# A change to a kernel

A Trainium2 kernel in raw Bass. Each change is traced through the code before it is run; then its result is given, and at the end why.

## The inputs

The reference program's inputs, by name, type and shape:

~~~text
x: float32 [4, 128, 512]
ctx_768: float32 [4, 2048, 384]
mask_BxS_bf1: bool [4, 128]
mask_BxS2_bf1: bool [4, 2048]
L0_xattn_Wq: float32 [512, 128]
L0_xattn_Wk: float32 [384, 128]
L0_xattn_Wv: float32 [384, 512]
L0_xattn_W_film_in: float32 [512, 1024]
L0_xattn_b_film_in: float32 [1024]
L0_xattn_W_film_out: float32 [512, 1024]
L0_xattn_b_film_out: float32 [1024]
L0_xattn_g_norm_in: float32 [512]
L0_xattn_b_norm_in: float32 [512]
L0_xattn_g_norm_out: float32 [512]
L0_xattn_b_norm_out: float32 [512]
L0_xattn_g_ffn: float32 [512]
L0_xattn_b_ffn: float32 [512]
L0_xattn_W1: float32 [512, 2048]
L0_xattn_b1: float32 [2048]
L0_xattn_W2: float32 [2048, 512]
L0_xattn_b2: float32 [512]
L0_xattn_log_dt: float32 [512]
L0_xattn_A_re: float32 [512, 64]
L0_xattn_A_im: float32 [512, 64]
L0_xattn_C_re: float32 [512, 64]
L0_xattn_C_im: float32 [512, 64]
L0_xattn_D_skip: float32 [512]
L0_xattn_mod_gate: float32 []
L0_attn_Wq: float32 [512, 512]
L0_attn_Wk: float32 [512, 512]
L0_attn_Wv: float32 [512, 512]
L0_attn_Wo: float32 [512, 512]
L0_ffn_gate_w: float32 [16, 512]
L0_ffn_w1: float32 [16, 512, 1024]
L0_ffn_w2: float32 [16, 1024, 512]
~~~

## The kernel

This version passes the check below. Parts that the changes do not touch are left out, as marked.

~~~python
import math
from contextlib import ExitStack
import numpy as np
import concourse.bass as bass
from concourse import mybir
P = 128
B, T, D = 4, 128, 512
G, DV = 2048, 384
XH, DH = 4, 32
TOPK = 32
NCH = 32
NST = 64
HID = 4 * D
NH = 16
E, F, CAP = 16, 1024, 80
KD = D // P
KV = DV // P
GC, GT = G // 512, G // P
NT = B * XH
LA, LB = 8, 16
SCALE = 1.0 / math.sqrt(DH)
EPS = 1e-5
MASKED = -1.0e30
TAKEN = -3.0e38
ROUND = float(1.5 * 2 ** 23)
TWO_PI = 6.283185
NSLOT = E * CAP
NROW = NSLOT + 2 * B * T
NXC = NSLOT // P
NPAIR, ROWS, TAIL = E // 2, 64, CAP - 64
FIRST = 2 * CAP + TAIL
XCH = [1] + [min((2 * CAP * (m + 1) + TAIL - 1) // P + 1, NXC) for m in range(1, NPAIR)] + [NXC]
GRP = [3 + 3 * m + XCH[m] - XCH[0] for m in range(NPAIR + 1)]
UP = [max(2 * m - 1, 0) for m in range(NPAIR)]
DOWN = [min(2 * m + 2, 2 * NPAIR - 1) for m in range(NPAIR)]
NPH, NSC = NT // 2, 5
VECS = ("b2", "g_out", "b_out")
PROJ = [("v", 0), ("v", 1), ("v", 2), ("q", 0), ("k", 0), ("v", 3)] + [(a, u) for u in range(1, 4) for a in "qk"]
PROJ_BANK = [6, 7, 6, 7, 6, 7, 6, 7, 6, 7, 6, 7]
CONST = {}
# ... lines 41 to 46 left out
NCONST = _at
NEAR = CONST["fxa"][0]
def shape_constants():
    c = np.zeros((P, NCONST), np.float32)
    def put(name, a):
        at, w = CONST[name]
        c[:, at:at + w] = a
# ... lines 54 to 85 left out
def sums_until(i):
    return 3 * (i // XH) + max(i % XH, 1)
def build(nc, I, out, xrows, yrows, kdram):
    fp32, bf16, u32, u8 = mybir.dt.float32, mybir.dt.bfloat16, mybir.dt.uint32, mybir.dt.uint8
    ALU, ACT, AX = mybir.AluOpType, mybir.ActivationFunctionType, mybir.AxisListType
    ctx = ExitStack()
    with ctx:
        def sb(name, shape, dt=fp32):
            return ctx.enter_context(nc.sbuf_tensor(name, shape, dt))
        class Sems(dict):
            def __missing__(self, name):
                self[name] = ctx.enter_context(nc.semaphore(name))
                return self[name]
        S_ = Sems()
        X = sb("X", [P, B, D])
        XT = sb("XT", [P, B, D])
        TT = sb("TT", [P, KD, D])
        QT = sb("QT", [P, B * T])
        CST = sb("CST", [P, NCONST])
        KA = sb("KA", [P, D])
        KP = sb("KP", [P, D])
        KB = sb("KB", [P, D])
        WQ = sb("WQ", [P, KD, P])
        WK = sb("WK", [P, KV, P])
        CCT = sb("CCT", [P, KV, B * T])
        CC = sb("CC", [P, DV])
        MU8 = sb("MU8", [P, G], u8)
        MROW = sb("MROW", [P, G], bf16)
        ONEB = sb("ONEB", [P, P], bf16)
        V32 = sb("V32", [P, 4, TOPK])
        FL = sb("FL", [P, 4])
        FQ = sb("FQ", [32, 4])
        SELB = sb("SELB", [P, B], bf16)
        FT = sb("FT", [32, 32])
        FTT = sb("FTT", [32, 32])
        FM = sb("FM", [1, 1], u32)
        EV = sb("EV", [P, TOPK])
        SM = sb("SM", [P, 4, 4])
        BN = sb("BN", [P, B, 6])
        MV = sb("MV", [P, B, 2])
        VE = sb("VE", [P, B])
        RS = sb("RS", [P, B])
        TM8 = sb("TM8", [P, B], u8)
        TM = sb("TM", [P, B])
        MG = sb("MG", [P, 1])
        DSK = sb("DSK", [P, KD])
        B1 = sb("B1", [P, HID // P])
        GFF = sb("GFF", [P, KD])
        BFF = sb("BFF", [P, KD])
# ... lines 135 to 138 left out
        PR = sb("PR", [P, B, E])
# ... lines 140 to 142 left out
        OH = sb("OH", [P, B, 2, E])
        PICK = sb("PICK", [P, B, E], bf16)
        TRIB = sb("TRIB", [P, P], bf16)
        RT = sb("RT", [P, B, E])
        RF = sb("RF", [P, B, E])
        R2 = sb("R2", [P, B, 2])
        SL = sb("SL", [P, B, 2])
        SLU = sb("SLU", [P, B, 2], u32)
        WT2 = sb("WT2", [P, B, 2])
        WS = sb("WS", [P, B, 4])
        EV3 = sb("EV3", [P, 1])
        GWT = sb("GWT", [P, KD, E])
        SCU = sb("SCU", [P, B, 2], u32)
        SC2 = sb("SC2", [P, B, 2])
        OKW = sb("OKW", [P, B, 2])
        LW = sb("LW", [P, B, 2])
        LS = sb("LS", [P, B, 2])
        IDB = sb("IDB", [P, P], bf16)
        CMB = sb("CMB", [P, P], bf16)
        WM = sb("WM", [P, 4, B])
        AR_W = 37888
        AR = sb("AR", [P, AR_W])
        def at(off, *shape):
            n = int(np.prod(shape))
            assert off + n <= AR_W
            v = AR[:, off:off + n]
            if len(shape) == 2:
                v = v.rearrange("p (a b) -> p a b", b=shape[1])
            elif len(shape) == 3:
                v = v.rearrange("p (a b c) -> p a b c", b=shape[1], c=shape[2])
            return v
        CTX = at(0, GT, DV)
        CXT = [at(6144, KV, 512), at(7680, KV, 512), at(0, KV, 512), at(1536, KV, 512)]
        KT = [at(9216, G), at(11264, G)]
        SC = [at(13312 + 2048 * n, G) for n in range(NSC)]
        W = [at(23552, G), X[:, :, :].rearrange("p b d -> p (b d)")]
        DS = TT[:, :, :].rearrange("p k d -> p (k d)")
        AT = at(25600, GT, P)
        XW = at(25600, G)
        ABC = at(25600, 4, D)
        SA = [at(31744 + 512 * n, D) for n in range(4)] + [CCT[:, n, :] for n in range(3)] \
            + [TT[:, n, :] for n in range(3)] + [at(31744 + 512 * n, D) for n in range(2)]
        ZT = at(27648, LB, P)
        MGN = at(29696, LB, P)
        PM = at(31744, P, LA)
        PW = at(32768, P, LA)
        AL, UT, A1, A2 = (at(33792 + 512 * n, D) for n in range(4))
        ZA = at(35840, P, LA)
        MA = at(36864, P, LA)
        KRAW = QT[:, :].rearrange("p (a b) -> p a b", b=P)
        KTD, DTE, RDEN = KA, KA, KP
        CAND = [KA[:, n * 256:(n + 1) * 256].rearrange("p (a b) -> p a b", b=8) for n in range(2)]
        RD = KP[:, :].rearrange("p (a b) -> p a b", b=LB)
        GRPS = P // 16
        GD = KB[:, :]
        WV = at(11264, KV, D)
        WFI = [at(6144 + 2 * D * k, 2 * D) for k in range(KD)]
        WFO = [at(o, 2 * D) for o in (19456, 20480, 13312, 14336)]
        G_IN, B_IN = at(10240, D), at(10752, D)
        BFI, BFO = at(29696, 2, D), at(30720, 2, D)
        CTT, XL = at(15360, KD, B * T), at(17408, B, D)
        U, US = [at(35840 + 512 * n, D) for n in range(4)], at(35328, D)
        GEL = at(0, HID // P, B * T)
        VEC = {n: at(11264 + 512 * k, D) for k, n in enumerate(VECS)}
        W1 = at(21504, KD, HID)
        W2 = at(29696, HID // P, D)
        WTR = at(21504, 4, KD, D)
        QA, KS, VA = at(29696, KD, B * T), at(31744, KD, B * T), at(33792, B, D)
        PB = at(35840, 4, B * T)
        PBT = at(13824, 4, B * T)
        ARC, AO = at(9728, B * T), at(19456, KD, B * T)
        ZRO = at(5632, D)
        XG = at(15872, NXC, D)
        XET = at(8192, KD, NSLOT + TAIL)
        EW = [at(0, 2, KD * F), at(29696, 2, KD * F), at(21504, 2, KD * F)]
        EW1 = [w.rearrange("p a (k n) -> p a k n", k=KD) for w in EW]
        EW2 = [w.rearrange("p a (k n) -> p a k n", k=F // P) for w in EW]
        GA = at(15872, B, 2, D)
        H, HTL = CCT[:, 0:2, :].rearrange("p a b -> p (a b)"), CCT[:, 2, :]
        HT = TT[:, 0:2, :].rearrange("p a (b c) -> p (a b) c", c=P)
        HTT = TT[:, 2, :].rearrange("p (a b) -> p a b", b=P)
        YT = [TT[:, 3, 0:256], TT[:, 3, 256:512]]
        Y = [XT[:, 0, :], XT[:, 1, :]]
        OWM, OWT = XT[:, 2, :], [XT[:, 3, :], KA[:, :]]
        OHF = at(13824, B, FIRST)
        OHM = KP[:, :].rearrange("p (a b) -> p a b", b=P)
        OHT = [v[:, :].rearrange("p (a b) -> p a b", b=P) for v in (KB, QT)]
        def c(name, rows=P):
            o, w = CONST[name]
            return CST[0:rows, o:o + w]
        ident = c("ident")
        PS = ctx.enter_context(nc.psum_tensor("PS", [P, 8, 512], fp32))
        block = ctx.enter_context(nc.Block())
        class Chain:
            def __init__(self, eng, name):
                self.eng, self.sem, self.n = eng, S_[name], 0
            def __call__(self, ins):
                self.n += 1
                ins.then_inc(self.sem, 1)
                self.eng.wait_ge(self.sem, self.n)
        @block.sync
        def _(eng):
            def load(dst, src, sem):
                eng.dma_start(dst, src).then_inc(S_[sem], 16)
            ctxv = I["ctx"].rearrange("b (j p) d -> b p j d", p=P)
            cxtv = I["ctxT"].rearrange("b (j p) g -> b p j g", p=P)
            def load_ctxT(n):
                b, k = divmod(n, GC)
                load(CXT[n if n < 4 else n % 2], cxtv[b, :, :, k * 512:k * 512 + 512],
                     f"ld_cxt{n if n < 4 else n % 2}")
            def load_ctx(b):
                for k in range(GC):
                    load(CTX[:, 4 * k:4 * k + 4, :], ctxv[b, :, 4 * k:4 * k + 4, :], f"ld_ctx{k}")
# ... lines 256 to 333 left out
            def load_half(s):
                for x in range(2):
                    if s in UP:
                        load(EW1[s % 3][:, x, :, :], w1v[2 * UP.index(s) + x], f"ld_e{s % 3}")
                    else:
                        load(EW2[s % 3][:, x, :, :], w2v[2 * DOWN.index(s) + x], f"ld_e{s % 3}")
# ... lines 340 to 348 left out
            for h in range(NXC // 2):
                lo = max(2 * h, 1)
                load(XG[:, lo:2 * h + 2, :], xgv[:, lo:2 * h + 2, :], f"ld_xg{h}")
            for s in range(3, 2 * NPAIR):
                if s - 3 in UP:
                    eng.wait_ge(S_["m1_ps"], UP.index(s - 3) + 1)
                else:
                    eng.wait_ge(S_["m2_ps"], DOWN.index(s - 3) + 1)
                load_half(s)
            for b in range(B):
# ... lines 359 to 362 left out
        def _(eng):
            link = Chain(eng, "pool_chain")
            def rstd(n, lo=0, hi=B):
                eng.wait_ge(S_["var"], n)
                eng.tensor_tensor(RS[:, lo:hi], VE[:, lo:hi], c("mhalf")[:, lo:hi], ALU.pow).then_inc(S_["rstd"], 1)
            def add_head(i):
# ... lines 369 to 372 left out
                if h == 1:
                    if b:
                        eng.wait_ge(S_["at_ps"], 4 * b)
                    else:
                        eng.wait_ge(S_["q_ps"], 2)
                    for half in (slice(0, G // 2), slice(G // 2, G)):
                        last = eng.tensor_tensor(DS[:, half], W[0][:, half], W[1][:, half], ALU.add)
                    last.then_inc(S_["added"], 1)
                else:
                    eng.wait_ge(S_["added"], sums_until(i) - 1)
                    for half in (slice(0, G // 2), slice(G // 2, G)):
                        last = eng.tensor_tensor(DS[:, half], DS[:, half], W[i % 2][:, half], ALU.add)
                    last.then_inc(S_["added"], 1)
            def fractions(q):
                eng.wait_ge(S_["whole"], q + 1)
                eng.tensor_tensor(ZA, ZA, MA, ALU.subtract).then_inc(S_["frac"], 1)
                for half in (slice(0, LB // 2), slice(LB // 2, LB)):
                    last = eng.tensor_tensor(ZT[:, half, :], ZT[:, half, :], MGN[:, half, :], ALU.subtract)
                last.then_inc(S_["frac"], 1)
            def magnitudes(q):
                eng.wait_ge(S_["trig"], 2 * q + 1)
                eng.tensor_tensor(PM, ZA, MA, ALU.mult).then_inc(S_["pm"], 1)
                eng.wait_ge(S_["pm"], q + 1)
                for lo, hi in ((0, NST), (NST, 0)):
                    eng.dma_start(PW[hi:hi + NST], PM[lo:lo + NST]).then_inc(S_["swap"], 16)
                eng.wait_ge(S_["trig"], 2 * q + 2)
                eng.tensor_tensor(ZT[:, 0:LB // 2, :], ZT[:, 0:LB // 2, :], MGN[:, 0:LB // 2, :], ALU.mult)
                eng.tensor_tensor(ZT[:, LB // 2:LB, :], ZT[:, LB // 2:LB, :], MGN[:, LB // 2:LB, :], ALU.mult)\
                   .then_inc(S_["steps"], 1)
            def powers(q):
                eng.wait_ge(S_["swap"], 32 * (q + 1))
                a1, a2 = (v[:, q * P:(q + 1) * P].unsqueeze(2).broadcast_to([P, P, LA]) for v in (A1, A2))
                link(eng.tensor_tensor(PM, PM, a1, ALU.mult))
                link(eng.tensor_tensor(PW, PW, a2, ALU.mult))
                eng.tensor_tensor(PM, PM, PW, ALU.subtract).then_inc(S_["powers"], 1)
            def gains(b):
                eng.wait_ge(S_["xn"], b + 1)
                link(eng.tensor_tensor(XL[:, b, :], XL[:, b, :], G_IN, ALU.mult))
                eng.tensor_tensor(XL[:, b, :], XL[:, b, :], B_IN, ALU.add).then_inc(S_["xlg"], 1)
# ... lines 412 to 482 left out
                rstd(8 + 2 * b, b, b + 1)
                rstd(9 + 2 * b, b, b + 1)
            for b in range(B):
                rstd(16 + b, b, b + 1)
            eng.wait_ge(S_["st_zero"], 16)
            eng.wait_ge(S_["slots"], 1)
            for b in range(B):
                for k in range(2):
                    eng.indirect_dma_start(xrows, bass.IndirectOffsetOnAxis(ap=SCU[:, b, k:k + 1], axis=0),
                                           XL[:, b, :], None).then_inc(S_["st_x"], 16)
            eng.wait_ge(S_["gslots"], 1)
            eng.wait_ge(S_["xg_ps"], NXC - 1)
            eng.wait_ge(S_["st_y0"], 16 * 6 * (NPAIR // 2))
            eng.wait_ge(S_["st_y1"], 16 * 6 * (NPAIR // 2 - 1))
            for b in range(B):
                for k in range(2):
                    eng.indirect_dma_start(GA[:, b, k, :], None, yrows, bass.IndirectOffsetOnAxis(
                        ap=SLU[:, b, k:k + 1], axis=0)).then_inc(S_[f"ld_g{b}"], 16)
        @block.scalar
        def _(eng):
            link = Chain(eng, "act_chain")
            def columns(b, bank, ps, done):
                eng.wait_ge(S_[ps], b + 1)
                eng.activation(TT[:, :, b * T:(b + 1) * T], PS[:, bank, :].rearrange("p (a b) -> p a b", b=T),
                               ACT.Copy).then_inc(S_[done], 1)
            def context_keys(b, chunks):
                for k in chunks:
                    n = GC * b + k
                    eng.wait_ge(S_["kt_ps"], n + 1)
                    if k == 0 and b >= 2:
                        eng.wait_ge(S_["s_ps"], 2 * GC * (b - 1))
                    eng.activation(KT[b % 2][:, k * 512:(k + 1) * 512], PS[:, 4 + n % 2, :], ACT.Copy)\
                       .then_inc(S_["kt_sb"], 1)
            def scores(m, chunks):
                for k in chunks:
                    n = GC * m + k
                    eng.wait_ge(S_["s_ps"], n + 1)
                    for j in range(2):
                        i = 2 * m + j
                        if k == 0 and i >= NSC:
                            eng.wait_ge(S_["masked"], i - NSC + 1)
                        eng.activation(SC[i % NSC][:, k * 512:(k + 1) * 512], PS[:, 2 * (k % 2) + j, :], ACT.Copy)\
                           .then_inc(S_["s_sb"], 1)
            def exponentials(m):
                eng.wait_ge(S_["topk"], m + 1)
                pair = [(i, V32[:, i % 4, :], SM[:, i % 4, :]) for i in (2 * m, 2 * m + 1)]
                for i, v, a in pair:
                    link(eng.activation(a[:, 0:1], v[:, 0:1], ACT.Copy, scale=-SCALE))
                for i, v, a in pair:
                    link(eng.activation(EV[:, :], v, ACT.Exp, bias=a[:, 0:1], scale=SCALE, accum_out=a[:, 1:2]))
# ... lines 533 to 541 left out
            def attended_rows(b, part):
                for k in part:
                    eng.wait_ge(S_["at_ps"], 4 * b + k + 1)
                    if b and k == 0:
                        eng.wait_ge(S_["cc_ps"], b)
                    eng.activation(AT[:, 4 * k:4 * k + 4, :], PS[:, 5 + k % 2, :]
                                   .rearrange("p (a b) -> p a b", b=P), ACT.Copy).then_inc(S_["at_sb"], 1)
            def attended(b):
                eng.wait_ge(S_["cc_ps"], b + 1)
                eng.activation(CC[:, :], PS[:, 6, 0:DV], ACT.Copy, scale=TM[:, b:b + 1]).then_inc(S_["cc_sb"], 1)
                eng.wait_ge(S_["cct_ps"], b + 1)
                eng.activation(CCT[:, :, b * T:(b + 1) * T], PS[:, 6, 0:DV].rearrange("p (a b) -> p a b", b=P),
                               ACT.Copy).then_inc(S_["cct_sb"], 1)
            def lag_turns(q):
                ut = UT[:, q * P:(q + 1) * P]
                if q:
                    eng.wait_ge(S_["g_ps"], q)
                for k in range(LA):
                    eng.activation(ZA[:, :, k], ut, ACT.Identity, bias=c("off1"), scale=float(LB * k))
            def step_turns(q):
                ut = UT[:, q * P:(q + 1) * P]
                for k in range(LB):
                    last = eng.activation(ZT[:, k, :], ut, ACT.Identity, bias=c("off1"), scale=float(k))
                last.then_inc(S_["turn"], 1)
            def powers(q):
                al = AL[:, q * P:(q + 1) * P]
                eng.wait_ge(S_["frac"], 2 * q + 2)
                link(eng.activation(ZA, ZA, ACT.Sin, scale=TWO_PI))
                link(eng.activation(ZT, ZT, ACT.Sin, scale=TWO_PI))
                eng.preload_act_table_set("natural_log_exp_and_others")
                for k in range(LA):
                    last = eng.activation(MA[:, :, k], al, ACT.Exp, scale=float(LB * k))
                last.then_inc(S_["trig"], 1)
                for k in range(LB):
                    last = eng.activation(MGN[:, k, :], al, ACT.Exp, scale=float(k))
                last.then_inc(S_["trig"], 1)
            def text_columns(b, bank):
                eng.wait_ge(S_["tr_ps"], b + 1)
                eng.activation(TT[:, :, b * T:(b + 1) * T], PS[:, bank, :].rearrange("p (a b) -> p a b", b=T),
                               ACT.Copy).then_inc(S_["tr_sb"], 1)
            eng.wait_ge(S_["ld_x"], 16)
            eng.dma_start(DTE[:, :], I["log_dt"].partition_broadcast(P)).then_inc(S_["ld_dt"], 16)
# ... lines 584 to 591 left out
            eng.wait_ge(S_["q_ps"], 1)
            eng.activation(QT[:, 0:T], PS[:, 6, 0:T], ACT.Copy).then_inc(S_["q_sb"], 1)
            eng.wait_ge(S_["ut"], 1)
            lag_turns(0)
# ... lines 596 to 606 left out
            for m in range(NPH + 1):
# ... lines 608 to 628 left out
                else:
# ... lines 630 to 636 left out
                    if m == 0:
                        for b in range(1, B):
                            text_columns(b, (5, 7)[b % 2])
                        eng.wait_ge(S_["q_ps"], 2)
                        eng.activation(QT[:, T:B * T], PS[:, 6, T:B * T], ACT.Copy).then_inc(S_["q_sb"], 1)
                    if m == 2:
                        eng.wait_ge(S_["ld_small"], 16 * 7)
                        link(eng.activation(TM[:, :], TM8[:, :], ACT.Copy))
                    if 2 <= q < 4:
                        attended(q - 2)
# ... lines 647 to 650 left out
            for k in range(KD):
                eng.wait_ge(S_["ct_ps"], k + 1)
                eng.activation(CTT[:, k, 0:3 * T], PS[:, k, 0:3 * T], ACT.Copy, scale=MG[:, 0:1])\
                   .then_inc(S_["ct_sb"], 1)
            eng.wait_ge(S_["ld_bf"], 32)
            for v in (BFI, BFO):
                eng.activation(v[:, 0, :], v[:, 0, :], ACT.Identity, bias=c("one"), scale=MG[:, 0:1])\
                   .then_inc(S_["gate"], 1)
                eng.activation(v[:, 1, :], v[:, 1, :], ACT.Copy, scale=MG[:, 0:1]).then_inc(S_["gate"], 1)
            attended_rows(3, range(4))
            attended(3)
            eng.wait_ge(S_["kt2_ps"], 1)
            eng.activation(KTD[:, :], PS[:, 5, :], ACT.Copy).then_inc(S_["ktd"], 1)
            eng.wait_ge(S_["ct_ps"], KD + 1)
            eng.activation(CTT[:, :, 3 * T:B * T], PS[:, 0, :].rearrange("p (a b) -> p a b", b=T),
                           ACT.Copy, scale=MG[:, 0:1]).then_inc(S_["ct_sb"], 1)
            eng.wait_ge(S_["spec_ps"], 1)
            for dst, bank in ((KA, 4), (KP, 5), (KB, 7)):
                eng.activation(dst[:, :], PS[:, bank, :], ACT.Copy).then_inc(S_["spec"], 1)
            def ffn_columns(b):
                eng.wait_ge(S_["th_ps"], b + 1)
                for k in range(KD):
                    last = eng.activation(TT[:, k, b * T:(b + 1) * T], PS[:, 5, k * P:(k + 1) * P], ACT.Identity,
                                          bias=BFF[:, k:k + 1], scale=GFF[:, k:k + 1])
                last.then_inc(S_["th_sb"], 1)
# ... lines 676 to 684 left out
            def projected(n):
                a, u = PROJ[n]
                dst = {"q": QA, "k": KS, "v": VA}[a]
                eng.wait_ge(S_["qkv_ps"], n + 1)
                eng.activation(dst[:, u, :], PS[:, PROJ_BANK[n], :], ACT.Copy).then_inc(S_["qkv_sb"], 1)
            def exponents(u):
                for j in range(4):
                    eng.wait_ge(S_["a_shift"], 4 * u + j + 1)
                    eng.activation(PB[:, j, :], PB[:, j, :], ACT.Exp, scale=SCALE).then_inc(S_["a_exp"], 1)
            def row_reciprocals(u):
                eng.wait_ge(S_["av_ps"], u + 1)
                if u:
                    eng.wait_ge(S_["ao_sb"], u)
                link(eng.activation(ARC, PS[:, 7, :], ACT.Ln))
                eng.activation(ARC, ARC, ACT.Exp, scale=-1.0).then_inc(S_["a_rec"], 1)
            def weights(u, part):
                for j in part:
                    eng.wait_ge(S_["pt_ps"], 4 * u + j + 1)
                    if u and j == 0:
                        eng.wait_ge(S_["av_ps"], u)
                    eng.activation(PBT[:, j, :], PS[:, 4 + j % 2, :], ACT.Copy).then_inc(S_["pt_sb"], 1)
            for n in range(3):
                projected(n)
# ... lines 708 to 733 left out
            for j in range(2):
                eng.wait_ge(S_["first_ps"], j + 1)
                eng.activation(XET[:, 2 * j:2 * j + 2, 0:FIRST], PS[:, j, 0:2 * FIRST]
                               .rearrange("p (a b) -> p a b", b=FIRST), ACT.Copy).then_inc(S_["first_sb"], 1)
            def pair_gelu(m):
                eng.wait_ge(S_["m1_ps"], m + 1)
                if m:
                    eng.wait_ge(S_["ht_ps"], 3 * m)
                eng.activation(H[:, 0:512], PS[:, 4, :], ACT.Gelu).then_inc(S_["h_sb"], 1)
                eng.activation(H[:, 512:1024], PS[:, 5, :], ACT.Gelu).then_inc(S_["h_sb"], 1)
                eng.activation(HTL, PS[:, 6, :], ACT.Gelu).then_inc(S_["h_sb"], 1)
            pair_gelu(0)
            for m in range(NPAIR):
                if m + 1 < NPAIR:
                    pair_gelu(m + 1)
                y, yt, st = Y[m % 2], YT[m % 2], f"st_y{m % 2}"
                eng.wait_ge(S_["m2_ps"], m + 1)
                if m >= 2:
                    eng.wait_ge(S_[st], 16 * 6 * (m // 2))
                eng.activation(y, PS[:, m % 2, :], ACT.Copy).then_inc(S_["y_sb"], 1)
                eng.activation(yt, PS[:, 2, 0:256], ACT.Copy).then_inc(S_["y_sb"], 1)
                if m + 1 < NPAIR:
                    eng.wait_ge(S_["y_sb"], 2 * (m + 1))
                    for x in range(2):
                        r = (2 * m + x) * CAP
                        eng.dma_start(yrows[r:r + ROWS, :], y[ROWS * x:ROWS * x + ROWS, :]).then_inc(S_[st], 16)
                        for n in range(2):
                            q = ROWS * x + 32 * n
                            eng.dma_start(yrows[r + ROWS:r + CAP, 256 * n:256 * n + 256], yt[q:q + TAIL, :])\
                               .then_inc(S_[st], 16)
        @block.vector
        def _(eng):
            link = Chain(eng, "dve_chain")
            exact_link = Chain(eng, "exact_chain")
            count = [0]
            def stats(src, b):
                count[0] += 1
                link(eng.bn_stats(out=BN[:, b, :], in_=src[:, b, :]))
                link(eng.bn_aggr(out=MV[:, b, :], in_=BN[:, b, :]))
                eng.tensor_scalar(VE[:, b:b + 1], MV[:, b, 1:2], EPS, None, ALU.add).then_inc(S_["var"], 1)
                return count[0]
            def normal(src, b, n, gain=None, bias=None, done=None):
                eng.wait_ge(S_["rstd"], n)
                last = eng.tensor_scalar(XL[:, b, :], src[:, b, :], MV[:, b, 0:1], RS[:, b:b + 1],
                                         ALU.subtract, ALU.mult)
                if gain is not None:
                    link(last)
                    link(eng.tensor_tensor(XL[:, b, :], XL[:, b, :], gain, ALU.mult))
                    last = eng.tensor_tensor(XL[:, b, :], XL[:, b, :], bias, ALU.add)
                if done:
                    last.then_inc(S_[done], 1)
                else:
                    link(last)
            def exact(i):
                s, v = SC[i % NSC], V32[:, i % 4, :]
                n0 = exact_link.n
                for r in range(TOPK // 8):
                    src = s if r == 0 else XW
                    exact_link(eng.max(v[:, 8 * r:8 * r + 8], src))
                    exact_link(eng.match_replace(out=XW, in_to_replace=v[:, 8 * r:8 * r + 8], in_values=src,
                                                 imm_value=TAKEN))
                exact_link(eng.tensor_scalar(XW, XW, TAKEN, None, ALU.is_equal))
                exact_link(eng.tensor_scalar(XW, XW, -TAKEN, TAKEN, ALU.mult, ALU.add))
                exact_link(eng.tensor_tensor(s, s, XW, ALU.add))
                return exact_link.n - n0
            def chunk_maxima(i):
                s, per = SC[i % NSC], 512 * NCH // G
                for k in range(GC):
                    eng.wait_ge(S_["s_sb"], 2 * (GC * (i // 2) + k) + i % 2 + 1)
                    for n in range(per * k, per * (k + 1)):
                        last = eng.max(CAND[0][:, n, :], s[:, n * G // NCH:(n + 1) * G // NCH])
                link(last)
# ... lines 806 to 836 left out
            def masked(i):
                eng.wait_ge(S_["e_done"], i + 1)
                eng.scalar_tensor_tensor(out=W[i % 2], in0=SC[i % NSC], in1=W[i % 2],
                                         scalar=V32[:, i % 4, TOPK - 1:TOPK],
                                         op0=ALU.is_ge, op1=ALU.mult).then_inc(S_["masked"], 1)
            def whole(q):
                eng.wait_ge(S_["turn"], q + 1)
                link(eng.tensor_scalar(MA, ZA, ROUND, -ROUND, ALU.add, ALU.add))
                eng.tensor_scalar(MGN, ZT, ROUND, -ROUND, ALU.add, ALU.add).then_inc(S_["whole"], 1)
            def diagonal(q):
                eng.wait_ge(S_["g_ps"], q + 1)
                m = c("diag").unsqueeze(1).broadcast_to([P, P, 4])
                link(eng.tensor_tensor(GD.rearrange("p (a b) -> p a b", b=4),
                                       PS[:, 7, :].rearrange("p (a b) -> p a b", b=4), m, ALU.mult))
                eng.reduce_sum(RD[:, GRPS * q:GRPS * (q + 1), :],
                               GD.rearrange("p (a b c) -> p a b c", b=LB, c=4), AX.X).then_inc(S_["diag"], 1)
# ... lines 853 to 910 left out
            def modulate(b):
                xl = XL[:, b, :]
                eng.wait_ge(S_["xlg"], b + 1)
                eng.wait_ge(S_["fi_ps"], b + 1)
                link(tt(US, PS[:, 0, :], BFI[:, 0, :], add))
                link(tt(xl, xl, US, mul))
                link(tt(xl, PS[:, 1, :], xl, add))
                tt(xl, xl, BFI[:, 1, :], add).then_inc(S_["x2"], 1)
            def last_powers():
                eng.wait_ge(S_["swap"], 32 * 4)
                a1, a2 = (v[:, 3 * P:4 * P].unsqueeze(2).broadcast_to([P, P, LA]) for v in (A1, A2))
                link(tt(PM, PM, a1, mul))
                link(tt(PW, PW, a2, mul))
                tt(PM, PM, PW, sub).then_inc(S_["powers"], 1)
# ... lines 925 to 964 left out
            def shift(u):
                for j in range(4):
                    n = 4 * u + j
                    s = PS[:, j, :].rearrange("p (a b) -> p a b", b=T)
                    eng.wait_ge(S_["as_ps"], n + 1)
                    link(eng.reduce_max(WM[:, j, :], s, AX.X))
                    if u:
                        eng.wait_ge(S_["pt_ps"], n - 3)
                    tt(PB[:, j, :].rearrange("p (a b) -> p a b", b=T), s,
                       WM[:, j, :].unsqueeze(2).broadcast_to([P, B, T]), sub).then_inc(S_["a_shift"], 1)
# ... lines 975 to 988 left out
            for b in range(B):
# ... lines 990 to 992 left out
                if b >= 2:
                    r = slice(0, 3) if b == 2 else slice(3, B)
                    n = r.stop - r.start
                    link(eng.tensor_copy(I8F[:, r, :], I8[:, r, 0:2]))
# ... lines 997 to 1002 left out
            link(eng.scalar_tensor_tensor(out=RT[:, :, :], in0=PS[:, 6, 0:B * E].rearrange("p (a b) -> p a b", b=E),
                                          scalar=1.0, in1=PICK[:, :, :], op0=add, op1=mul))
            for x, lo, w in ((0, 0, CAP), (1, CAP, CAP), (2, 2 * CAP, TAIL)):
                tt(OHF[:, :, lo:lo + w], c("slot")[:, 1:w + 1].unsqueeze(1).broadcast_to([P, B, w]),
                   RT[:, :, x:x + 1].broadcast_to([P, B, w]), ALU.is_equal).then_inc(S_["ohf"], 1)
            for k in range(2):
                link(tt(RF[:, :, :], RT[:, :, :], OH[:, :, k, :], mul))
                link(eng.reduce_sum(R2[:, :, k], RF[:, :, :], AX.X))
            link(ts(OKW[:, :, :], R2[:, :, :], float(CAP + 1), None, ALU.is_lt))
            spare = c("spare").rearrange("p (a b) -> p a b", b=2)
            link(eng.scalar_tensor_tensor(out=SL[:, :, :], in0=I8F[:, :, :], scalar=float(CAP), in1=R2[:, :, :],
# ... lines 1014 to 1041 left out
            def row_columns(n, g):
                lo = max(n * P, FIRST)
                eng.wait_ge(S_["xg_ps"], n)
                eng.tensor_copy(XET[:, :, lo:(n + 1) * P], PS[:, (3, 7)[g % 2], :]
                                .rearrange("p (a b) -> p a b", b=P)[:, :, lo - n * P:P]).then_inc(S_["tg_sb"], 1)
# ... lines 1047 to 1066 left out
        def _(eng):
            mm = eng.matmul
            def tr(dst, src, rows=P, **kw):
                return eng.transpose(dst, src, c("ident", rows)[:, 0:rows])
            def text_columns(b, bank):
                eng.wait_ge(S_["xt"], b + 1)
                for k in range(KD):
                    last = tr(PS[:, bank, k * P:(k + 1) * P], XT[:, b, k * P:(k + 1) * P])
                last.then_inc(S_["tr_ps"], 1)
            def queries(lo, hi):
                eng.wait_ge(S_["tr_sb"], hi)
                for k in range(KD):
                    last = mm(PS[:, 6, lo * T:hi * T], WQ[:, k, :], TT[:, k, lo * T:hi * T],
                              start=k == 0, stop=k == KD - 1)
                last.then_inc(S_["q_ps"], 1)
            def columns(b, bank, xl, done):
                eng.wait_ge(S_["xl"], xl + b + 1)
                for k in range(KD):
                    last = tr(PS[:, bank, k * P:(k + 1) * P], XL[:, b, k * P:(k + 1) * P])
                last.then_inc(S_[done], 1)
            def context_keys(b, chunks):
                for k in chunks:
                    n = GC * b + k
                    slot = n if n < 4 else n % 2
                    eng.wait_ge(S_[f"ld_cxt{slot}"], 16 * (n // 2 if n >= 4 else 1) if slot < 2 else 16)
                    if n >= 2:
                        eng.wait_ge(S_["kt_sb"], n - 1)
                    for j in range(KV):
                        last = mm(PS[:, 4 + n % 2, :], WK[:, j, :], CXT[slot][:, j, :],
                                  start=j == 0, stop=j == KV - 1)
                    last.then_inc(S_["kt_ps"], 1)
# ... lines 1098 to 1115 left out
            def attended_rows(b, part):
                eng.wait_ge(S_["added"], 3 * (b + 1))
                eng.wait_ge(S_["kt_sb"], GC * min(b + 3, B))
                eng.wait_ge(S_["cct_sb"], b)
                for k in part:
                    if k >= 2:
                        eng.wait_ge(S_["at_sb"], 4 * b + k - 1)
                    for g in range(4):
                        n = 4 * k + g
                        last = tr(PS[:, 5 + k % 2, g * P:(g + 1) * P], DS[:, n * P:(n + 1) * P])
                    last.then_inc(S_["at_ps"], 1)
            def context_rows(b):
                eng.wait_ge(S_["at_sb"], 4 * (b + 1))
                for g in range(GT):
                    if g % 4 == 0:
                        eng.wait_ge(S_[f"ld_ctx{g // 4}"], 16 * (b + 1))
                    last = mm(PS[:, 6, 0:DV], AT[:, g, :], CTX[:, g, :], start=g == 0, stop=g == GT - 1)
                last.then_inc(S_["cc_ps"], 1)
            def attended(b):
                eng.wait_ge(S_["cc_sb"], b + 1)
                for k in range(KV):
                    last = tr(PS[:, 6, k * P:(k + 1) * P], CC[:, k * P:(k + 1) * P])
                last.then_inc(S_["cct_ps"], 1)
            def lags(q):
                eng.wait_ge(S_["powers"], q + 1)
                eng.wait_ge(S_["steps"], q + 1)
                if q:
                    eng.wait_ge(S_["diag"], q)
                for g in range(GRPS):
                    for j in range(4):
                        d = slice(16 * g + 4 * j, 16 * g + 4 * j + 4)
                        last = mm(PS[32 * j:32 * j + 32, 7, 64 * g:64 * g + 64],
                                  PM[:, d, :].rearrange("p m a -> p (m a)"), ZT[:, :, d], start=True, stop=True)
                last.then_inc(S_["g_ps"], 1)
# ... lines 1150 to 1162 left out
            for m in range(NPH + 1):
# ... lines 1164 to 1174 left out
                else:
# ... lines 1176 to 1189 left out
                    if 1 <= q < 4:
                        lags(q - 1)
            def film(b, w, bank, sem):
                for j in range(2):
                    for k in range(KD):
                        last = mm(PS[:, bank + j, :], CTT[:, k, b * T:(b + 1) * T], w[k][:, j * D:(j + 1) * D],
                                  start=k == 0, stop=k == KD - 1)
                last.then_inc(S_[sem], 1)
            def film_in(b):
                if b:
                    eng.wait_ge(S_["x2"], b)
                eng.wait_ge(S_["ct_sb"], KD if b < 1 else KD + 1)
                film(b, WFI, 0, "fi_ps")
            def film_out(b):
                eng.wait_ge(S_["x3"], b)
                film(b, WFO, 6, "fo_ps")
            def transform(b):
                eng.wait_ge(S_["x2"], b + 1)
                eng.wait_ge(S_["yf"], b)
                for n, m in enumerate(("fxa", "fxb")):
                    last = mm(PS[:, 2 + n, :], c(m), XL[:, b, :], start=True, stop=True)
                last.then_inc(S_["xf_ps"], 1)
            def inverse(b):
                eng.wait_ge(S_["yf"], b + 1)
                eng.wait_ge(S_["x3"], b)
                mm(PS[:, 4, :], c("ga"), U[0], start=True, stop=False)
                mm(PS[:, 4, :], c("gb"), U[2], start=False, stop=True).then_inc(S_["y_ps"], 1)
            eng.wait_ge(S_["ld_wv"], 16)
            eng.wait_ge(S_["cct_sb"], 3)
# ... lines 1219 to 1242 left out
            eng.wait_ge(S_["ktd"], 1)
            for m, bank in (("fxa", 4), ("fkp", 5), ("fkb", 7)):
                last = mm(PS[:, bank, :], c(m), KTD[:, :], start=True, stop=True)
            last.then_inc(S_["spec_ps"], 1)
            film_in(1)
# ... lines 1248 to 1260 left out
            def up(f, lo, hi):
                for k in range(KD):
                    last = mm(PS[:, f % 8, lo * T:hi * T], W1[:, k, f * P:(f + 1) * P], TT[:, k, lo * T:hi * T],
                              start=k == 0, stop=k == KD - 1)
                return last
# ... lines 1266 to 1287 left out
            def project(n):
                a, u = PROJ[n]
                if n >= 2:
                    eng.wait_ge(S_["qkv_sb"], n - 1)
                for k in range(KD):
                    if a == "v":
                        last = mm(PS[:, PROJ_BANK[n], :], TT[:, k, u * P:(u + 1) * P], WTR[:, 2, k, :],
                                  start=k == 0, stop=k == KD - 1)
                    else:
                        last = mm(PS[:, PROJ_BANK[n], :], WTR[:, "qk".index(a), k, u * P:(u + 1) * P], TT[:, k, :],
                                  start=k == 0, stop=k == KD - 1)
                last.then_inc(S_["qkv_ps"], 1)
# ... lines 1300 to 1309 left out
            def block_scores(u):
                eng.wait_ge(S_["qkv_sb"], 5 if u == 0 else 6 + 2 * u)
                for j in range(4):
                    if u:
                        eng.wait_ge(S_["a_shift"], 4 * u - 3 + j)
                    mm(PS[:, j, :].rearrange("p (a b) -> p a b", b=T), IDB[:, :],
                       CMB[:, :].unsqueeze(1).broadcast_to([P, B, T]), start=True, stop=False)
                for b in range(B):
                    t = slice(b * T, (b + 1) * T)
                    for j in range(4):
                        r = slice(DH * j, DH * j + DH)
                        last = mm(PS[:, j, t], QA[r, u, t], KS[r, u, t], start=False, stop=b == B - 1)
                        if b == B - 1:
                            last.then_inc(S_["as_ps"], 1)
            def block_transposes(u, part):
                for j in part:
                    n = 4 * u + j
                    eng.wait_ge(S_["a_exp"], n + 1)
                    if n >= 2:
                        eng.wait_ge(S_["pt_sb"], n - 1)
                    for b in range(B):
                        last = tr(PS[:, 4 + j % 2, b * P:(b + 1) * P], PB[:, j, b * T:(b + 1) * T])
                    last.then_inc(S_["pt_ps"], 1)
            def output(b, ks):
                t = slice(b * T, (b + 1) * T)
                if ks[0] == 0:
                    eng.wait_ge(S_["a_shift"], 13 + b)
                for k in ks:
                    last = mm(PS[:, b, :], AO[:, k, t], WTR[:, 3, k, :], start=k == 0, stop=k == KD - 1)
                if ks[-1] == KD - 1:
                    last.then_inc(S_["o_ps"], 1)
            def block_values(u):
# ... lines 1342 to 1345 left out
                for b in range(B):
                    t = slice(b * T, (b + 1) * T)
                    for j in range(4):
                        r, h = slice(DH * j, DH * j + DH), 4 * u + j
                        mm(PS[r, 6, t], VA[:, b, DH * h:DH * h + DH], PBT[:, j, t], start=True, stop=True)
                for j in range(4):
                    r = slice(DH * j, DH * j + DH)
                    last = mm(PS[r, 7, :], c("ones")[:, 0:DH], PBT[:, j, :], start=True, stop=True)
                last.then_inc(S_["av_ps"], 1)
            eng.wait_ge(S_["maskb"], 3)
# ... lines 1356 to 1383 left out
            def gate(b):
                eng.wait_ge(S_["tm_sb"], b + 1)
                for k in range(KD):
                    last = mm(PS[:, 6 + b // 3, b % 3 * E:(b % 3 + 1) * E], TT[:, k, b * T:(b + 1) * T], GWT[:, k, :],
                              start=k == 0, stop=k == KD - 1)
                return last
# ... lines 1390 to 1402 left out
            def row_columns(n, g):
                eng.wait_ge(S_[f"ld_xg{n // 2}"], 16)
                if g >= 2:
                    eng.wait_ge(S_["tg_sb"], g - 1)
                for k in range(KD):
                    last = tr(PS[:, (3, 7)[g % 2], k * P:(k + 1) * P], XG[:, n, k * P:(k + 1) * P])
                last.then_inc(S_["xg_ps"], 1)
            def pair_up(m):
                w, a, s = EW1[UP[m] % 3], 2 * m * CAP, UP[m]
                eng.wait_ge(S_[f"ld_e{s % 3}"], 32 * (s // 3 + 1))
                if m:
                    eng.wait_ge(S_["tg_sb"], GRP[m] - 3)
                    eng.wait_ge(S_["h_sb"], 3 * m)
                else:
                    eng.wait_ge(S_["first_sb"], 2)
                for j in range(2):
                    for k in range(KD):
                        for q in range(4):
                            x, at_ = q // 2, a + CAP * (q // 2) + 32 * (q % 2)
                            mm(PS[32 * q:32 * q + 32, 4 + j, :], XET[:, k, at_:at_ + 32],
                               w[:, x, k, 512 * j:512 * j + 512], start=k == 0, stop=k == KD - 1)
                for k in range(KD):
                    for q in range(4):
                        x, j, at_ = q // 2, q % 2, a + CAP * (q // 2) + ROWS
                        last = mm(PS[32 * q:32 * q + 32, 6, :], XET[:, k, at_:at_ + 32],
                                  w[:, x, k, 512 * j:512 * j + 512], start=k == 0, stop=k == KD - 1)
                last.then_inc(S_["m1_ps"], 1)
            def pair_down(m):
                w, s = EW2[DOWN[m] % 3], DOWN[m]
                eng.wait_ge(S_[f"ld_e{s % 3}"], 32 * (s // 3 + 1))
                eng.wait_ge(S_["tg_sb"], GRP[m + 1])
                if m:
                    eng.wait_ge(S_["y_sb"], 2 * m)
                for f in range(F // P):
                    for q in range(4):
                        mm(PS[32 * q:32 * q + 32, m % 2, :], HT[:, f, 32 * q:32 * q + 32], w[:, q // 2, f, :],
                           start=f == 0, stop=f == F // P - 1)
                for f in range(F // P):
                    for q in range(4):
                        x, n = q // 2, q % 2
                        at_ = ROWS * x + 32 * (f // 4)
                        last = mm(PS[32 * q:32 * q + 32, 2, 0:256], HTT[:, f % 4, at_:at_ + 32],
                                  w[:, x, f, 256 * n:256 * n + 256], start=f == 0, stop=f == F // P - 1)
                last.then_inc(S_["m2_ps"], 1)
            eng.wait_ge(S_["ohf"], 3)
            for j in range(2):
                for x in range(2):
                    k = 2 * j + x
                    for b in range(B):
                        last = mm(PS[:, j, x * FIRST:(x + 1) * FIRST], XL[:, b, k * P:(k + 1) * P], OHF[:, b, :],
                                  start=b == 0, stop=b == B - 1)
                last.then_inc(S_["first_ps"], 1)
            pair_up(0)
            eng.wait_ge(S_["ohl"], 1)
            for n, src in enumerate((OHM, OHT[0], OHT[1])):
                if n == 2:
                    eng.wait_ge(S_["tg_sb"], 1)
                for b in range(B):
                    last = tr(PS[:, (3, 7)[n % 2], b * P:(b + 1) * P], src[:, b, :])
                last.then_inc(S_["ow_ps"], 1)
            for m in range(NPAIR):
                for n in range(XCH[m], XCH[m + 1]):
                    row_columns(n, GRP[m] + n - XCH[m])
                eng.wait_ge(S_["h_sb"], 3 * (m + 1))
                for j in range(3):
                    g = GRP[m + 1] - 3 + j
                    eng.wait_ge(S_["tg_sb"], g - 1)
                    for f in range(4):
                        src = H[:, (4 * j + f) * P:(4 * j + f + 1) * P] if j < 2 else HTL[:, f * P:(f + 1) * P]
                        last = tr(PS[:, (3, 7)[g % 2], f * P:(f + 1) * P], src)
                    last.then_inc(S_["ht_ps"], 1)
                if m + 1 < NPAIR:
                    pair_up(m + 1)
                pair_down(m)
            eng.wait_ge(S_["y_sb"], 2 * NPAIR)
            for b in range(B):
                t, bank = slice(b * T, (b + 1) * T), (4, 5, 3, 7)[b]
                mm(PS[:, bank, :], OWM[:, t], Y[(NPAIR - 1) % 2], start=True, stop=False)
                mm(PS[:, bank, 0:256], OWT[0][:, t], YT[(NPAIR - 1) % 2], start=False, stop=False)
                mm(PS[:, bank, 256:512], OWT[1][:, t], YT[(NPAIR - 1) % 2], start=False, stop=True)\
                    .then_inc(S_["last_ps"], 1)
_ARGS = {"x": "x", "ctx": "ctx_768", "ctxT": "ctx_768", "mask_x": "mask_BxS_bf1", "mask_ctx": "mask_BxS2_bf1",
         "Wq": "L0_xattn_Wq", "Wk": "L0_xattn_Wk", "Wv": "L0_xattn_Wv", "W_film_in": "L0_xattn_W_film_in",
         "b_film_in": "L0_xattn_b_film_in", "W_film_out": "L0_xattn_W_film_out",
         "b_film_out": "L0_xattn_b_film_out", "g_in": "L0_xattn_g_norm_in", "b_in": "L0_xattn_b_norm_in",
         "g_out": "L0_xattn_g_norm_out", "b_out": "L0_xattn_b_norm_out", "g_ffn": "L0_xattn_g_ffn",
         "b_ffn": "L0_xattn_b_ffn", "W1": "L0_xattn_W1", "b1": "L0_xattn_b1", "W2": "L0_xattn_W2",
         "b2": "L0_xattn_b2", "log_dt": "L0_xattn_log_dt", "A_re": "L0_xattn_A_re", "A_im": "L0_xattn_A_im",
         "C_re": "L0_xattn_C_re", "C_im": "L0_xattn_C_im", "D_skip": "L0_xattn_D_skip",
         "mod_gate": "L0_xattn_mod_gate", "Aq": "L0_attn_Wq", "Ak": "L0_attn_Wk", "Av": "L0_attn_Wv",
         "Ao": "L0_attn_Wo", "gate_w": "L0_ffn_gate_w", "w1": "L0_ffn_w1", "w2": "L0_ffn_w2"}
def kernel(**inputs):
    import numpy as _np
    import concourse.bacc as _bacc
    from concourse import mybir as _mybir
    from concourse.bass_utils import run_bass_kernel_spmd as _run
    nc = _bacc.Bacc("TRN2", target_bir_lowering=False, num_devices=1)
    arrays, aps = {}, {}
    for name, arg in _ARGS.items():
# ... lines 1502 to 1514 left out
        aps[name] = nc.dram_tensor(f"in_{name}", a.shape, _mybir.dt.from_np(a.dtype), kind="ExternalInput").ap()
    arrays["in_consts"] = shape_constants()
    aps["consts"] = nc.dram_tensor("in_consts", (P, NCONST), _mybir.dt.float32, kind="ExternalInput").ap()
    out = nc.dram_tensor("out", (B, T, D), _mybir.dt.float32, kind="ExternalOutput").ap()
    xrows = nc.dram_tensor("token_rows", (NROW, D), _mybir.dt.float32, kind="Internal").ap()
    yrows = nc.dram_tensor("expert_rows", (NSLOT - 2 * CAP, D), _mybir.dt.float32, kind="Internal").ap()
    kdram = nc.dram_tensor("s4d_kernel", (D, LA * LB), _mybir.dt.float32, kind="Internal").ap()
    build(nc, aps, out, xrows, yrows, kdram)
    r = _run(nc, [arrays], core_ids=[0])
    return r.results[0]["out"]
~~~

## The check

Each version is built for the chip and then run in the instruction-level simulator with its race detector on. The run must end, and the outputs must be finite and agree with the reference within bounds. A version can fail by a data race, a semaphore race, a deadlock, NaN or inf, wrong values, a read of memory that it has not written, or a refusal by the build. The simulator fills memory that was never written with NaN and refuses most reads of bytes that still belong to an earlier tile.

## Change 1, to the kernel above

~~~diff
--- before.py
+++ after.py
@@ -495,6 +495,8 @@
             eng.wait_ge(S_["st_y0"], 16 * 6 * (NPAIR // 2))
             eng.wait_ge(S_["st_y1"], 16 * 6 * (NPAIR // 2 - 1))
             for b in range(B):
+                if b == B // 2:
+                    eng.wait_ge(S_["m2_ps"], NPAIR)
                 for k in range(2):
                     eng.indirect_dma_start(GA[:, b, k, :], None, yrows, bass.IndirectOffsetOnAxis(
                         ap=SLU[:, b, k:k + 1], axis=0)).then_inc(S_[f"ld_g{b}"], 16)
@@ -747,20 +749,25 @@
                 if m + 1 < NPAIR:
                     pair_gelu(m + 1)
                 y, yt, st = Y[m % 2], YT[m % 2], f"st_y{m % 2}"
-                eng.wait_ge(S_["m2_ps"], m + 1)
+                eng.wait_ge(S_["mt_ps"], m + 1)
                 if m >= 2:
                     eng.wait_ge(S_[st], 16 * 6 * (m // 2))
-                eng.activation(y, PS[:, m % 2, :], ACT.Copy).then_inc(S_["y_sb"], 1)
                 eng.activation(yt, PS[:, 2, 0:256], ACT.Copy).then_inc(S_["y_sb"], 1)
                 if m + 1 < NPAIR:
-                    eng.wait_ge(S_["y_sb"], 2 * (m + 1))
+                    eng.wait_ge(S_["y_sb"], 2 * m + 1)
+                    for x in range(2):
+                        r = (2 * m + x) * CAP + ROWS
+                        for n in range(2):
+                            q = ROWS * x + 32 * n
+                            eng.dma_start(yrows[r:r + TAIL, 256 * n:256 * n + 256], yt[q:q + TAIL, :])\
+                               .then_inc(S_[st], 16)
+                eng.wait_ge(S_["m2_ps"], m + 1)
+                eng.activation(y, PS[:, m % 2, :], ACT.Copy).then_inc(S_["y_sb"], 1)
+                if m + 1 < NPAIR:
+                    eng.wait_ge(S_["y_sb"], 2 * m + 2)
                     for x in range(2):
                         r = (2 * m + x) * CAP
                         eng.dma_start(yrows[r:r + ROWS, :], y[ROWS * x:ROWS * x + ROWS, :]).then_inc(S_[st], 16)
-                        for n in range(2):
-                            q = ROWS * x + 32 * n
-                            eng.dma_start(yrows[r + ROWS:r + CAP, 256 * n:256 * n + 256], yt[q:q + TAIL, :])\
-                               .then_inc(S_[st], 16)
         @block.vector
         def _(eng):
             link = Chain(eng, "dve_chain")
@@ -1435,14 +1442,15 @@
                     eng.wait_ge(S_["y_sb"], 2 * m)
                 for f in range(F // P):
                     for q in range(4):
-                        mm(PS[32 * q:32 * q + 32, m % 2, :], HT[:, f, 32 * q:32 * q + 32], w[:, q // 2, f, :],
-                           start=f == 0, stop=f == F // P - 1)
-                for f in range(F // P):
-                    for q in range(4):
                         x, n = q // 2, q % 2
                         at_ = ROWS * x + 32 * (f // 4)
                         last = mm(PS[32 * q:32 * q + 32, 2, 0:256], HTT[:, f % 4, at_:at_ + 32],
                                   w[:, x, f, 256 * n:256 * n + 256], start=f == 0, stop=f == F // P - 1)
+                last.then_inc(S_["mt_ps"], 1)
+                for f in range(F // P):
+                    for q in range(4):
+                        last = mm(PS[32 * q:32 * q + 32, m % 2, :], HT[:, f, 32 * q:32 * q + 32], w[:, q // 2, f, :],
+                                  start=f == 0, stop=f == F // P - 1)
                 last.then_inc(S_["m2_ps"], 1)
             eng.wait_ge(S_["ohf"], 3)
             for j in range(2):
@@ -1474,12 +1482,15 @@
                 if m + 1 < NPAIR:
                     pair_up(m + 1)
                 pair_down(m)
+            bank = (4, 5, 3, 7)
+            eng.wait_ge(S_["y_sb"], 2 * NPAIR - 1)
+            for b in range(B):
+                for n in range(2):
+                    mm(PS[:, bank[b], 256 * n:256 * n + 256], OWT[n][:, b * T:(b + 1) * T], YT[(NPAIR - 1) % 2],
+                       start=n == 0, stop=False)
             eng.wait_ge(S_["y_sb"], 2 * NPAIR)
             for b in range(B):
-                t, bank = slice(b * T, (b + 1) * T), (4, 5, 3, 7)[b]
-                mm(PS[:, bank, :], OWM[:, t], Y[(NPAIR - 1) % 2], start=True, stop=False)
-                mm(PS[:, bank, 0:256], OWT[0][:, t], YT[(NPAIR - 1) % 2], start=False, stop=False)
-                mm(PS[:, bank, 256:512], OWT[1][:, t], YT[(NPAIR - 1) % 2], start=False, stop=True)\
+                mm(PS[:, bank[b], :], OWM[:, b * T:(b + 1) * T], Y[(NPAIR - 1) % 2], start=False, stop=True)\
                     .then_inc(S_["last_ps"], 1)
 _ARGS = {"x": "x", "ctx": "ctx_768", "ctxT": "ctx_768", "mask_x": "mask_BxS_bf1", "mask_ctx": "mask_BxS2_bf1",
          "Wq": "L0_xattn_Wq", "Wk": "L0_xattn_Wk", "Wv": "L0_xattn_Wv", "W_film_in": "L0_xattn_W_film_in",
~~~

### Trace

**1. Hunks.**
- H1 (GpSimd): adds `wait_ge(S_["m2_ps"], NPAIR)` at `b == 2`, before the gathers into `GA[:, b, k, :]`. Touches GA, yrows, m2_ps.
- H2 (ScalarE): waits on the new `mt_ps`, copies `yt` from bank 2, stores the four tail pieces, then waits on `m2_ps`, copies `y` from bank `m % 2` and stores two main pieces. Touches y_sb, st_y0/1.
- H3 (TensorE `pair_down`): the tail group (bank 2, HTT) runs first and raises `mt_ps`; the main group (bank `m % 2`, HT) runs second and raises `m2_ps`.
- H4 (TensorE end): OWT matmuls go first behind `y_sb >= 15` with `start=n == 0`; the OWM matmul goes last with `start=False`, behind `y_sb >= 16`. Banks 4, 5, 3, 7.

**2. Constants.** NPAIR = 8, CAP = 80, TAIL = 16, NXC = 10, FIRST = 176. XCH = [1,3,4,6,7,8,9,10,10]. GRP[m] = 2 + 3m + XCH[m], so GRP[1] = 8, GRP[7] = 33, GRP[8] = 36. DOWN[7] = 15, so the last pair uses EW[0].

**3. y_sb counts.** For each m, `yt` raises y_sb to 2m+1 and `y` to 2m+2.
- m=0: tail stores wait for 1, main stores for 2. m=3: 7 and 8. m=6: 13 and 14. m=7: no stores, final count 16.
- Only ScalarE increments y_sb, and the next increment is issued after the wait on the same queue. Each value therefore names one copy.
- `pair_down(m)` waits for `2 * m`, which covers both copies of m-1. Bank 2 and bank `m % 2` are free.

**4. Bank overlap in `pair_down`.** ScalarE now reads `PS[:, 2, 0:256]` while TensorE writes bank 0 or 1. The Trainium skill, PSUM — Partial Sum Buffer, says collisions arise within one bank and quadrant and that matmuls complete in program order. These banks differ, and `mt_ps` sits on the last tail matmul. `mt_ps` rises once per pair to 8, and the waits are 1..8.

**5. Stores.** Each pair still has 4 + 2 = 6 DMAs on `st_y{m % 2}`.
- The tail rows are `r:r + TAIL` with r = (2m+x)·80 + 64, the same rows as `r + ROWS:r + CAP`. For m=6, x=1 they are 1104..1119, inside the 1120 rows of yrows.
- The wait `16 * 6 * (m // 2)` comes before `yt` is overwritten and also guards `y`. At m=2 it is 96, the full count of pair 0, with nothing else issued on st_y0. At m=7 it is 288 (pairs 1, 3, 5).
- GpSimd waits for 384 and 288, the final totals.

**6. m2_ps readers.** SyncE reloads an EW slot after `m2_ps >= DOWN.index(s - 3) + 1`. `m2_ps` is still on the last matmul of `pair_down`, after both groups have read `w`.

**7. Does GA overlap something still being read?** GA spans AR 15872..19968. The last pair reads EW[0] (0..8192) and HT, HTT in TT. XG shares offset 15872 and is closed by `xg_ps >= 9`. XET is at 8192 with 4·1296 = 5184 words, ending at 13376. H1 only adds a wait, and value 8 is reached without any gather in the printed lines.

**8. What the gathers now wait on.** st_y0 = 384 needs the main stores of pair 6, which follow `m2_ps >= 7` as before. No order is lost.

**9. Overwriting HT and HTT.** VectorE copies banks 3/7 into HT and HTT for pair m+1 after `ht_ps`. Those transposes follow `pair_down(m)` on TensorE, so both groups of pair m have completed. The copy lines are left out (1047 to 1066) and are unchanged.

**10. Deadlock?**
- ScalarE at m runs `pair_gelu(m + 1)`, needing m1_ps ≥ m+2 and ht_ps ≥ 3(m+1). Both come before `pair_down(m)` on TensorE.
- ScalarE then waits for mt_ps and m2_ps of m. `pair_down(m)` needs only y_sb ≥ 2m, tg_sb and ld_e.
- At the end TensorE waits for 15, raised after mt_ps = 8, and then 16, raised after m2_ps = 8. Both semaphores precede those waits on TensorE. No cycle forms.

**11. H4, are the banks free at y_sb ≥ 15?**
- Banks 4 and 5 were last read by `pair_gelu(7)`. TensorE already waited `h_sb >= 3 * (m + 1)` = 24 at m=7.
- Banks 3 and 7 were last read by VectorE copies counted on tg_sb. `pair_down(7)` waited `tg_sb >= GRP[8]` = 36, which covers groups g = 33, 34, 35.
- ScalarE's concurrent read is bank 1 (7 % 2), none of 4, 5, 3, 7.
- `YT[1]` is complete at y_sb = 15 and `Y[1]` at 16.

**12. Are OWT[0], OWT[1] and OWM written?** They are XT[:,3], KA and XT[:,2], filled from the three `ow_ps` transposes, which GRP[0] = 3 counts as the first tg_sb groups. Their copy lines are left out. `tg_sb >= 36` has passed, and the earlier start only drops one ScalarE copy into XT[:,1], a different row.

**13. Written-bits in H4, bank 4, b=0.** The Trainium skill, PSUM — Partial Sum Buffer, states that a start matmul clears the bits of the whole 2 KiB bank on the quadrants it writes, and that a matmul without start overwrites where the bit is clear and adds where it is set.
- n=0, `start=True`: OWT[0][:, 0:128] gives M = 128, so all four quadrants are cleared over 512 columns, and columns 0..255 are written and set.
- n=1, `start=False`: columns 256..511 have clear bits, so stale data is overwritten and the bits are set.
- OWM, `start=False`: all 512 bits are set, so it adds.
- The sum equals the old OWM·Y plus the two tail halves. That page lists this idiom, start on the first matmul only with disjoint columns.

**14. Does another start intervene?** b = 1, 2, 3 start in banks 5, 3 and 7, and a start clears only its own bank. Four groups stay open in four separate banks. No transpose or start matmul lies between the two loops. Banks 3 and 7 last held fp32 transposes, and the n=0 start resets their bits.

**15. Legality.** Operands, shapes and dtypes are those of the old matmuls: lhsT [128,128], rhs [128,256] or [128,512], output within one bank. One semaphore is added, against the 256 on the core, of which some are reserved. The total cannot be formed from the printed lines, and about a hundred names appear. `last_ps` still rises once per b, on the matmul that finishes the bank.

**16. Weighing.** No count, bank or ordering fault was found. The riskiest new access is the `start=False` write to `PS[:, bank[b], 256:512]` over old contents. It is closed by `start=n == 0` on the preceding matmul in the same bank, given a simulator that follows the written-bits. Next is the early write to banks 3 and 7, closed by `wait_ge(S_["tg_sb"], GRP[m + 1])`. The forecast is a pass.

Verdict before the run: it passes the check (chance of passing: 85 in 100).

### Result

The version passed the check. It also gave the right result on a Trainium2 chip.

## Why change 1 passed

A near version failed with a data race:

~~~text
PsumBankConflict: PSUM bank conflict (core 0): PE WRITE(PS) and the earlier PE WRITE(PS) both use PSUM bank 5, partitions 0-31, and nothing orders them: the earlier instruction is PE instruction #2135 and engine PE is only synchronized with PE instructions through #2101. PSUM collision: two Tensor Engine matmuls from different row tiles (stationary operands at SBUF partitions 32 and 0, tiling mode 32x128) write the same PSUM bank quadrant (partitions 0-127 and 0-127) without ordering. The PE array runs different row tiles of one tiling mode concurrently; on trn2 this is NRT error 1004 (PSUM_COLLISION) at 4 or more fp32 columns per matmul and silently wrong sums at 1-2 columns.
[cut]
~~~

From that version to this one:

~~~diff
--- before.py
+++ after.py
@@ -1485,9 +1485,8 @@
             bank = (4, 5, 3, 7)
             eng.wait_ge(S_["y_sb"], 2 * NPAIR - 1)
-            for s in range(B):
-                for q in range(4):
-                    b, n, r = (q + s) % B, q % 2, slice(32 * q, 32 * q + 32)
-                    mm(PS[:, bank[b], 256 * n:256 * n + 256], OWT[n][r, b * T:(b + 1) * T],
-                       YT[(NPAIR - 1) % 2][r, :], start=s == 0, stop=False)
+            for b in range(B):
+                for n in range(2):
+                    mm(PS[:, bank[b], 256 * n:256 * n + 256], OWT[n][:, b * T:(b + 1) * T], YT[(NPAIR - 1) % 2],
+                       start=n == 0, stop=False)
             eng.wait_ge(S_["y_sb"], 2 * NPAIR)
             for b in range(B):
~~~

The weakest place is the new tail loop after the last `pair_down`, where two OWT matmuls share each bank. Two things keep it right.

First, `OWT[n][:, b * T:(b + 1) * T]` and `YT[(NPAIR - 1) % 2]` span all 128 partitions, so no row tiling arises. The Trainium skill, TensorE: Matmul & The Clock Gate, says matmuls whose operands are sliced into distinct row groups run concurrently.

Second, `start=n == 0` clears the bank's written-bits once. The n = 1 matmul then overwrites columns 256 to 511, and the `start=False` OWM matmul adds. The Trainium skill, PSUM — Partial Sum Buffer, lists this idiom and states the deciding rule: different row tiles may not write one bank at once, and software must order them.

The near version cut both operands with `r = slice(32 * q, 32 * q + 32)` and chose `b = (q + s) % B`. Bank 5 is `bank[1]`. It is written at s = 0 by q = 1 (partitions from 32) and at s = 1 by q = 0 (partitions from 0), three matmuls later, with no wait between. That is the loop's only pair in bank 5 whose stationary operands start at partitions 32 and 0, as in the message. The message and the skill page agree on error 1004. No chip run of the near version is shown.

The trace in hindsight. Steps 13 and 14 decided it, with step 15's shape, lhsT [128,128]. The trace never named row tiles, the hazard that this shape excludes.

Step 9 holds on TensorE, since the transposes of pair m+1 are issued after `pair_down(m)` and, as step 4 says, matmuls complete in program order; the VectorE copies that it and step 12 rely on are in left-out lines. Step 3 is false for the last pair: "the next increment is issued after the wait on the same queue" fails at m = 7, where no `y_sb` wait lies between the two copies, and only ScalarE's in-order queue makes 15 name `yt`. The trace's values hold otherwise: GRP[1] = 8, GRP[7] = 33, GRP[8] = 36.

Step 15's "about a hundred names" was an estimate. The build and chip runs settle the semaphore count and the `start=False` overwrite.

To carry over. When a change reorders or splits matmuls whose accumulation is open at once in one PSUM bank and quadrant, check that only the first one issued there carries start, and that no two unordered matmuls of one tiling mode writing that bank and quadrant have operands starting at different row tiles.
